# A change to a kernel

A Trainium2 kernel in raw Bass. Each change is traced through the code before it is run; then its result is given, and at the end why.

## The inputs

The reference program's inputs, by name, type and shape:

~~~text
L0_attn_x: float32 [16, 512, 256]
L0_attn_wq: float32 [256, 256]
L0_attn_bq: float32 [256]
L0_attn_wk: float32 [256, 256]
L0_attn_bk: float32 [256]
L0_attn_wv: float32 [256, 256]
L0_attn_bv: float32 [256]
L0_attn_wbeta: float32 [256, 16]
L0_attn_bbeta: float32 [16]
L0_attn_wo: float32 [256, 256]
L0_attn_bo: float32 [256]
L0_attn_w1: float32 [256, 1024]
L0_attn_b1: float32 [1024]
L0_attn_w2: float32 [1024, 256]
L0_attn_b2: float32 [256]
L0_attn_ln1_scale: float32 [256]
L0_attn_ln2_scale: float32 [256]
L0_ffn_weight: float32 [256, 256]
L0_ffn_disha: float32 [64, 256]
~~~

## The kernel

This version passes the check below. Parts that the changes do not touch are left out, as marked.

~~~python
from contextlib import ExitStack
import concourse.bass as bass
from concourse import mybir
F32 = mybir.dt.float32
F16 = mybir.dt.float16
ALU = mybir.AluOpType
ACT = mybir.ActivationFunctionType
P = 128
B, S, D, H, FF = 16, 512, 256, 16, 1024
E = D // H
C = 32
CHUNKS = S // C
G4 = 4
BG = B // G4
KT = D // P
MT = FF // P
Q4 = 4
HH = 2
# ... lines 19 to 22 left out
RH = G4 // 2
HN = RH * P
# ... lines 25 to 27 left out
class Rota:
# ... lines 29 to 33 left out
        for ph, fills in phases.items():
# ... lines 35 to 43 left out
    def bank(self, name):
        return self.banks[self.at[name][1]]
    def count(self, name, which, p):
        ph, b, before, _, _ = self.at[name]
# ... lines 48 to 51 left out
    def on_free(self, name, p):
        _, b, _, last, _ = self.at[name]
# ... lines 54 to 57 left out
    def on_act(self, name, p):
        return self.sems[1][self.at[name][1]], self.count(name, 1, p) + 1
# ... lines 60 to 73 left out
def gated_delta_block(nc, A):
    x, out = A["L0_attn_x"], A["out"]
    ctx = ExitStack()
    with ctx:
        def sb(name, shape, dt=F32):
            return ctx.enter_context(nc.sbuf_tensor(name, shape, dt))
        def sem(name):
            return ctx.enter_context(nc.semaphore(name))
# ... lines 82 to 99 left out
        w1 = sb("w1", [P, 2, KT, FF], F16)
# ... lines 101 to 118 left out
        ptmp = sb("ptmp", [P, KT, BG * HH, C])
# ... lines 120 to 149 left out
        ge = sb("ge", [P, 2, 2, HN])
        gg = sb("gg", [P, 2, MT, HN], F16)
        mv2, sdy, rdy = sb("mv2", [P, G4, 2]), sb("sdy", [P, G4]), sb("rdy", [P, G4])
        bn6d = sb("bn6d", [P, G4, 6])
        ps = [ctx.enter_context(nc.psum_tensor(f"ps{i}", [P, 512], F32)) for i in range(8)]
        state, ubank, xbank = ps[0], ps[1], [ps[2], ps[3]]
        w_loaded, setup_pool, setup_act = sem("w_loaded"), sem("setup_pool"), sem("setup_act")
        setup_dve, setup_pe = sem("setup_dve"), sem("setup_pe")
        x_loaded, stats_ready, sd1_ready = sem("x_loaded"), sem("stats_ready"), sem("sd1_ready")
        ms_ready, sd2_ready, hs_ready = sem("ms_ready"), sem("sd2_ready"), sem("hs_ready")
        rn_ready, knhi_ready = sem("rn_ready"), sem("knhi_ready")
        kn_split, kblk_ready, beta_ready = sem("kn_split"), sem("kblk_ready"), sem("beta_ready")
        phi_ready, p_ready = sem("phi_ready"), sem("p_ready")
        inv_ready = sem("inv_ready")
        sh_ready, sblk_ready, ksqs_done = sem("sh_ready"), sem("sblk_ready"), sem("ksqs_done")
        rj_ready, rh_ready, r_ready = sem("rj_ready"), sem("rh_ready"), sem("r_ready")
        thi_ready, tlo_ready = sem("thi_ready"), sem("tlo_ready")
        u_filled, uh_ready, ublk_ready = sem("u_filled"), sem("uh_ready"), sem("ublk_ready")
# ... lines 168 to 174 stand in the diff
        own, pown = Steps(), Steps()
        a_fills = [("hT0", "AV"), ("hT1", "AV"), ("k0", "A"), ("k1", "A"), ("q0", "AV"), ("q1", "AV"),
                   ("ks0", "A"), ("ks1", "A"), ("kr0", "V"), ("kr1", "V"), ("v0", "A"), ("v1", "A"), ("beta", "A")]
        a_fills += [(f"G{r}{g}", "AV") for r in range(G4) for g in range(KT)]
# ... lines 179 to 198 stand in the diff
            passes = ((0, 0), (0, 1), (1, 0))
            for n, (a, b) in enumerate(passes):
                ins = nc.tensor.matmul(out_, lh(a), rh(b), start=first and n == 0,
                                       stop=last and n == 2, skip_group_check=skip)
# ... lines 203 to 207 left out
        def sp_load_a(sp, c, first=False):
            if not first:
                sp.wait_ge(*ra.on_filled("hT1", c - 1))
            for b in range(BG):
                sp.dma_start(xa[b * C:(b + 1) * C, :, :], tokens(x, c, b)).then_inc(x_loaded, 16)
        def sp_load_d(sp, d, k):
            for b in range(BG):
                sp.dma_start(xd[b * C:(b + 1) * C, k, :, :], tokens(x, d, b)).then_inc(xd_loaded, 16)
        def sp_store(sp, d, k):
            sp.wait_ge(*rd.on_dve("ff0", d))
            sp.wait_ge(*rd.on_dve("ff1", d))
            for b in range(BG):
                sp.dma_start(tokens(out, d, b), xd[b * C:(b + 1) * C, k, :, :]).then_inc(out_stored, 16)
            sp.wait_ge(out_stored, d * (16 * BG) + 16 * BG)
            sp.sem_inc(xd_free, 1)
        def pe_turn(pe, a):
            for h in range(2):
                n = f"hT{h}"
                pe.wait_ge(hs_ready, a * G4 + (h + 1) * RH)
# ... lines 227 to 251 left out
        def pe_norms(pe, a):
            for g in range(KT):
                n = f"ks{g}"
                pe.wait_ge(*ra.on_act(f"k{g}", a))
# ... lines 256 to 260 left out
        def pe_norms_back(pe, a):
            for g in range(KT):
                n = f"kr{g}"
                pe.wait_ge(rn_ready, a * KT + g + 1)
                pe.wait_ge(*ra.on_free(n, a))
                for r in range(G4):
                    ins = nc.tensor.transpose(ra.bank(n)[:, r * P:(r + 1) * P], ksq[:, g, r * P:(r + 1) * P],
                                              ident[:, :])
                ins.then_inc(ra.filled(n), 1)
        def pe_gram(pe, a, r):
            pe.wait_ge(kblk_ready, a * G4 + r + 1)
            for g in range(KT):
                n = f"G{r}{g}"
                pe.wait_ge(*ra.on_free(n, a))
                for b in range(BG):
                    u = g * BG + b
                    ins = mm3(ra.bank(n)[:, b * P:(b + 1) * P],
# ... lines 278 to 287 stand in the diff
                for i in range(8):
                    for s in reversed(range(SEL)):
# ... lines 290 to 295 stand in the diff
            for s in reversed(range(SEL)):
                hp = slice(s * LN, (s + 1) * LN)
                ins = turn64(ra.bank("LB")[:, 0:R64], beta_j[hp, :], hp)
            ins.then_inc(ra.filled("LB"), 1)
        def pe_t(pe, c):
            pe.wait_ge(inv_ready, c + 1)
            for i8 in range(4):
                n = f"TF{i8}"
                pe.wait_ge(*rd.on_free(n, c))
                pe.sem_inc(pe_passed, 1)
                for i in range(8):
                    for s in reversed(range(SEL)):
                        hp = slice(s * LN, (s + 1) * LN)
                        ins = turn64(rd.bank(n)[:, i * LN:(i + 1) * LN],
                                     tl[hp, i8 * 8 + i, :, :].rearrange("p q m -> p (q m)"), hp)
                ins.then_inc(rd.filled(n), 1)
        def pe_ksqs(pe, c, k, r):
            pe.wait_ge(sblk_ready, c * G4 + r + 1)
            pe.wait_ge(o_ready, floor0(c * G4 + r - 1))
# ... lines 315 to 334 left out
        def pe_s_and_o(pe, c, k, r):
            pe.wait_ge(ublk_ready, c * G4 + r + 1)
            pe.wait_ge(p_ready, c * G4 + r + 1)
# ... lines 338 to 352 left out
        def add_row(out_, which):
            nc.tensor.matmul(out_, ones_row[:, :], bias_rows[:, 0, which, :], start=True, stop=False)
            nc.tensor.matmul(out_, ones_row[:, :], bias_rows[:, 1, which, :], start=False, stop=False)
        def pe_out_proj(pe, d, h):
            n = f"x1{h}"
            pe.wait_ge(o_ready, d * G4 + (h + 1) * RH)
# ... lines 359 to 365 left out
        def pe_turn_d(pe, d, tag, ready):
            for h in range(2):
                n = f"{tag}{h}"
                pe.wait_ge(ready, d * G4 + (h + 1) * RH)
                pe.wait_ge(*rd.on_free(n, d))
                for r in range(RH):
                    for t in range(KT):
                        s = (r * KT + t) * P
                        ins = nc.tensor.transpose(rd.bank(n)[:, s:s + P], x1[:, h * RH + r, t * P:(t + 1) * P],
                                                  ident[:, :])
                ins.then_inc(rd.filled(n), 1)
        def pe_w1(pe, d, h, fills):
            pe.wait_ge(*rd.on_dve(f"h1{h}", d))
            for m2 in fills:
                n = f"w1{h}{m2}"
                pe.wait_ge(*rd.on_free(n, d))
                for j in range(2):
                    m = m2 * 2 + j
                    for t in range(KT):
# ... lines 385 to 400 stand in the diff
                n = f"ff{h}"
                pe.wait_ge(*rd.on_dve(f"h2{h}", d))
                pe.wait_ge(*rd.on_free(n, d))
                for r in range(RH):
                    s = (h * RH + r) * P
                    for t in range(KT):
# ... lines 407 to 422 stand in the diff
                pe_beta(pe, c + 1)
                pe_gram(pe, c + 1, 0)
            if d:
                pe_turn_d(pe, c - 1, "h1", hs1_ready)
            if a:
                pe_gram(pe, c + 1, 1)
            if d:
                pe_w1(pe, c - 1, 0, [0])
            if a:
                pe_gram(pe, c + 1, 2)
            if d:
                pe_w1(pe, c - 1, 0, [1])
            if a:
                pe_gram(pe, c + 1, 3)
            if d:
                pe_w1(pe, c - 1, 0, [2])
            pe_ksqs(pe, c, k, 0)
# ... lines 440 to 475 stand in the diff
            return tile[:, z, :, h * HN:(h + 1) * HN].rearrange("p t (r n) -> p t r n", r=RH)
        def act_norm1(act, a):
# ... lines 478 to 531 left out
        def act_p_high(act, a, k, r):
            act.wait_ge(*ra.on_dve(f"G{r}0", a))
            act.wait_ge(*ra.on_dve(f"G{r}1", a))
            nc.scalar.activation(p_part(0, k, r), ptmp[:, :, :, :], ACT.Copy).then_inc(phi_ready, 1)
        def p_part(z, k, r):
            return pt[:, z, k, :, r * BG:(r + 1) * BG, :, :].rearrange("p g b h i -> p g (b h) i")
# ... lines 538 to 557 left out
        def act_t_blocks(act, c, r):
            act.wait_ge(u_filled, c * G4 + r)
            if r == 0:
                act.wait_ge(*rd.on_act("TF3", c))
            for q in range(Q4):
                ins = nc.scalar.activation(tblk[:, 0, :, q, :], tt[:, 0, r * UN:(r + 1) * UN, :], ACT.Copy,
                                           scale=quad_col[:, q:q + 1])
            ins.then_inc(thi_ready, 1)
        def act_r(act, c, r):
            act.wait_ge(rj_ready, c * G4 + r + 1)
            nc.scalar.activation(rr16[:, 0, r % 2, :, :], rj[:, :, :], ACT.Copy).then_inc(rh_ready, 1)
        def act_u(act, c, r):
            act.wait_ge(u_filled, c * G4 + r + 1)
            nc.scalar.activation(uc[:, r % 2, 0, :], ubank[:, 0:UN * E], ACT.Copy).then_inc(uh_ready, 1)
        def act_o(act, c, r, d):
            act.wait_ge(o_filled, c * G4 + r + 1)
            if d:
                act.wait_ge(*rd.on_filled(f"x1{r // RH}", c - 1))
            src = xbank[r % 2][:, :].rearrange("p (b g s) -> p g b s", b=BG, g=KT)[:, :, :, C:2 * C]
            dst = of[:, 0, r, :, :].rearrange("p g (b t) -> p g b t", b=BG)
            nc.scalar.activation(dst, src, ACT.Copy).then_inc(oh_ready, 1)
        def act_layer_norm(act, d, k):
            act.wait_ge(xd_loaded, d * (16 * BG) + 16 * BG)
            for r in range(G4):
                ins = nc.scalar.activation(x1[:, r, :], xd[:, k, r, :], ACT.Identity, bias=nmr[:, k, r:r + 1],
                                           scale=rsd[:, k, r:r + 1])
            ins.then_inc(lnx_ready, 1)
        def act_squares(act, d):
            for r in range(G4):
                act.wait_ge(*rd.on_dve(f"x1{r // RH}", d))
                nc.scalar.activation(ge[:, r // 2, r % 2, :], x1[:, r, :], ACT.Square,
                                     accum_out=ssq[:, r:r + 1]).then_inc(ssq_ready, 1)
            act.wait_ge(ssq_ready, (d + 1) * G4)
            nc.scalar.activation(sdr[:, :], ssq[:, :], ACT.Sqrt, bias=eps_rms[:, 0:1],
                                 scale=1.0 / D).then_inc(sdr_ready, 1)
        def act_turned_d(act, d, tag):
            for h in range(2):
                n = f"{tag}{h}"
                act.wait_ge(*rd.on_filled(n, d))
                nc.scalar.activation(col_halves(hd, 0, h), row_halves(rd.bank(n)),
                                     ACT.Copy).then_inc(rd.act_read(n), 1)
        def act_gelu(act, d, h, fills):
# ... lines 600 to 607 stand in the diff
                                         ACT.Gelu_apprx_tanh, bias=b1_cols[:, m:m + 1])
                    ins = nc.scalar.activation(gg[:, 0, m, :], rd.bank(n)[:, j * HN:(j + 1) * HN],
                                               ACT.Gelu_apprx_tanh, bias=b1_cols[:, m:m + 1])
                ins.then_inc(rd.act_read(n), 1)
# ... lines 612 to 624 stand in the diff
                act_squares(act, c - 1)
            if a:
# ... lines 627 to 629 left out
            if d:
                act_turned_d(act, c - 1, "h1")
# ... lines 632 to 648 left out
            act_r(act, c, 0)
# ... lines 650 to 653 left out
            act_r(act, c, 1)
            act_t(act, c)
            act_t_blocks(act, c, 0)
            act_u(act, c, 0)
            act_t_blocks(act, c, 1)
# ... lines 659 to 686 stand in the diff
                dve.wait_ge(lnx_ready, n - 1)
            V.tensor_copy(rsd[:, k, :], rstd[:, :])
# ... lines 689 to 691 left out
        def dve_norm1(dve, a):
            dve.wait_ge(x_loaded, a * (16 * BG) + 16 * BG)
            for r in range(G4):
                V.bn_stats(bn6[:, r, :], xa[:, r, :]).then_inc(dve_step, own.one())
            dve.wait_ge(dve_step, own.n)
            for r in range(G4):
                ins = V.bn_aggr(mv[:, r, :], bn6[:, r, :])
            ins.then_inc(stats_ready, 1)
# ... lines 700 to 708 left out
        def dve_norm3(dve, a):
            dve.wait_ge(sd2_ready, a + 1)
            V.reciprocal(rr[:, :], sd2[:, :]).then_inc(dve_step, own.one())
            dve.wait_ge(dve_step, own.n)
            V.tensor_tensor(rr[:, :], rr[:, :], rstd[:, :], ALU.mult).then_inc(dve_step, own.one())
            dve.wait_ge(dve_step, own.n)
            for r in range(G4):
                V.tensor_scalar(xa[:, r, :], xa[:, r, :], mv[:, r, 0:1], rr[:, r:r + 1],
                                ALU.subtract, ALU.mult).then_inc(hs_ready, 1)
        def dve_turned(dve, a):
            for h in range(2):
                n = f"hT{h}"
                dve.wait_ge(*ra.on_act(n, a))
                V.tensor_tensor(col_halves(hf, 1, h), row_halves(ra.bank(n)), col_halves(hf, 0, h),
                                ALU.subtract).then_inc(ra.dve_read(n), 1)
        def dve_queries(dve, a, k):
            for g in range(KT):
                n = f"q{g}"
                dve.wait_ge(*ra.on_act(n, a))
                V.scalar_tensor_tensor(out=kq[:, 1, k, 1, g, :], in0=ra.bank(n)[:, :],
                                       scalar=qkv_bias[:, 1, g:g + 1], in1=kq[:, 0, k, 1, g, :],
                                       op0=ALU.add, op1=ALU.subtract).then_inc(ra.dve_read(n), 1)
        def dve_norms(dve, a):
            for g in range(KT):
                dve.wait_ge(*ra.on_act(f"ks{g}", a))
# ... lines 734 to 740 left out
        def dve_beta(dve, a):
            dve.wait_ge(*ra.on_act("beta", a))
# ... lines 743 to 748 left out
        def dve_keys(dve, a):
            for g in range(KT):
                n = f"kr{g}"
                dve.wait_ge(*ra.on_filled(n, a))
                V.tensor_tensor(kraw[:, g, :], kraw[:, g, :], ra.bank(n)[:, :], ALU.mult).then_inc(ra.dve_read(n), 1)
        def dve_keys_low(dve, a, k):
            dve.wait_ge(knhi_ready, a * KT + KT)
            V.tensor_tensor(kq[:, 1, k, 0, :, :], kraw[:, :, :], kq[:, 0, k, 0, :, :],
                            ALU.subtract).then_inc(kn_split, 1)
            dve.wait_ge(kn_split, a + 1)
# ... lines 759 to 771 left out
        def dve_p_mask(dve, a, r):
            dve.wait_ge(p_ready, a * G4 + r)
            for g in range(KT):
                n = f"G{r}{g}"
                dve.wait_ge(*ra.on_act(n, a))
# ... lines 777 to 785 stand in the diff
            dve.wait_ge(dve_step, own.n)
        def dve_s_blocks(dve, c, r):
# ... lines 788 to 795 left out
        def dve_t(dve, c):
            for i8 in range(4):
                n = f"TF{i8}"
                dve.wait_ge(*rd.on_act(n, c))
                i8s = slice(i8 * 8, i8 * 8 + 8)
                V.tensor_tensor(tt[:, 1, :, i8s].rearrange("p l i -> p i l"),
                                rd.bank(n)[:, :].rearrange("p (i l) -> p i l", i=8),
                                tt[:, 0, :, i8s].rearrange("p l i -> p i l"), ALU.subtract).then_inc(rd.dve_read(n), 1)
# ... lines 804 to 811 left out
        def dve_r(dve, c, k, r):
            dve.wait_ge(ksqs_done, c * G4 + r + 1)
            src = xbank[r % 2][:, :].rearrange("p (b g s) -> p b g s", b=BG, g=KT)[:, :, :, 0:C]
            val = vf[:, k, :, r * P:(r + 1) * P].rearrange("p g (b t) -> p b g t", b=BG)
            V.tensor_tensor(rf[:, :, :].rearrange("p (b g) t -> p b g t", b=BG), val, src,
                            ALU.subtract).then_inc(dve_step, own.one())
            dve.wait_ge(dve_step, own.n)
            V.transpose(rj[:, :, :].rearrange("p u t -> p (u t)"),
                        rf[:, :, :].rearrange("p u t -> p (u t)")).then_inc(rj_ready, 1)
        def dve_r_low(dve, c, r):
            dve.wait_ge(rh_ready, c * G4 + r + 1)
            V.tensor_tensor(rr16[:, 1, r % 2, :, :], rj[:, :, :], rr16[:, 0, r % 2, :, :],
                            ALU.subtract).then_inc(r_ready, 1)
# ... lines 825 to 834 left out
        def dve_u(dve, c, r):
            dve.wait_ge(uh_ready, c * G4 + r + 1)
            V.tensor_tensor(uc[:, r % 2, 1, :], ubank[:, 0:UN * E], uc[:, r % 2, 0, :],
                            ALU.subtract).then_inc(dve_step, own.one())
# ... lines 839 to 844 left out
        def dve_o(dve, c, r):
# ... lines 846 to 848 left out
            V.tensor_tensor(dst[:, 1], src, dst[:, 0], ALU.subtract).then_inc(o_ready, 1)
        def dve_x1(dve, d, h):
# ... lines 851 to 853 left out
            rs = slice(h * RH, (h + 1) * RH)
            V.tensor_tensor(x1[:, rs, :], rd.bank(n)[:, :].rearrange("p (r d) -> p r d", r=RH), x1[:, rs, :],
# ... lines 856 to 866 left out
        def dve_turned_d(dve, d, tag):
            for h in range(2):
                n = f"{tag}{h}"
# ... lines 870 to 881 stand in the diff
            rs = slice(h * RH, (h + 1) * RH)
            V.tensor_tensor(xd[:, k, rs, :], rd.bank(n)[:, :].rearrange("p (r d) -> p r d", r=RH), xd[:, k, rs, :],
                            ALU.add).then_inc(rd.dve_read(n), 1)
            dve.wait_ge(*rd.on_dve(n, d))
            for r in range(h * RH, (h + 1) * RH):
                V.bn_stats(bn6d[:, r, :], xd[:, k, r, :]).then_inc(dve_step, own.one())
        def dve_y_stats(dve, d):
            dve.wait_ge(dve_step, own.n)
            for r in range(G4):
                ins = V.bn_aggr(mv2[:, r, :], bn6d[:, r, :])
            ins.then_inc(y_stats, 1)
        def dve_y_norm(dve, d, k):
            dve.wait_ge(sdy_ready, d + 1)
            V.reciprocal(rdy[:, :], sdy[:, :]).then_inc(dve_step, own.one())
            dve.wait_ge(dve_step, own.n)
            for r in range(G4):
                V.tensor_scalar(x1[:, r, :], xd[:, k, r, :], mv2[:, r, 0:1], rdy[:, r:r + 1],
                                ALU.subtract, ALU.mult).then_inc(hs2_ready, 1)
        def dve_out(dve, d, k):
            for h in range(2):
                n = f"ff{h}"
                dve.wait_ge(*rd.on_filled(n, d))
                rs = slice(h * RH, (h + 1) * RH)
                V.tensor_tensor(xd[:, k, rs, :], rd.bank(n)[:, :].rearrange("p (r d) -> p r d", r=RH), xd[:, k, rs, :],
                                ALU.add).then_inc(rd.dve_read(n), 1)
        def dve_a(dve, a, k, first=False):
            dve_norm1(dve, a)
            dve_norm2(dve, a)
            dve_norm3(dve, a)
# ... lines 911 to 914 left out
            dve_keys(dve, a)
            dve_beta(dve, a)
            dve_keys_low(dve, a, k)
# ... lines 918 to 939 stand in the diff
                dve_rms(dve, l)
            if a:
                dve_key_blocks(dve, n, 1 - k, 1)
                dve_p_mask(dve, n, 0)
# ... lines 944 to 974 stand in the diff
            dve_t(dve, c)
            dve_t_blocks(dve, c, 0)
# ... lines 977 to 1020 stand in the diff
                pool.wait_ge(*rd.on_filled("TF2", a - 1))
                pool.wait_ge(*rd.on_filled("TF3", a - 1))
            pool.wait_ge(*ra.on_act("LA3", a))
            pool.wait_ge(*ra.on_act("LA2", a))
            pool.wait_ge(*ra.on_act("LB", a))
# ... lines 1026 to 1036 left out
            for j in range(C - 1):
# ... lines 1038 to 1044 left out
                last = g.tensor_tensor(dst, dst, tmp, ALU.subtract)
                if j == C - 2:
                    last.then_inc(inv_ready, 1)
                else:
                    last.then_inc(pool_step, pown.one())
# ... lines 1050 to 1059 left out
        loads = [(w1_in, rows(A["L0_attn_w1"])), (w2_in, rows(A["L0_attn_w2"])),
# ... lines 1061 to 1063 left out
                 (dish[0:R64, :], A["L0_ffn_disha"]), (dish[R64:P, :], A["L0_ffn_disha"]),
                 (ln_cols[:, 0, :], A["L0_attn_ln1_scale"].rearrange("(t p) -> p t", p=P)),
                 (ln_cols[:, 1, :], A["L0_attn_ln2_scale"].rearrange("(t p) -> p t", p=P)),
                 (b1_cols[:, :], A["L0_attn_b1"].rearrange("(t p) -> p t", p=P)),
                 (bias_in[:, 0, :], A["L0_attn_bo"].rearrange("(a n) -> a n", a=1)),
                 (bias_in[:, 1, :], A["L0_attn_b2"].rearrange("(a n) -> a n", a=1))]
        for i, w in enumerate(("bk", "bq", "bv")):
            loads.append((qkv_bias[:, i, :], A[f"L0_attn_{w}"].rearrange("(t p) -> p t", p=P)))
        bb = A["L0_attn_bbeta"].rearrange("(g q h a) -> g q h a", g=KT, q=Q4, a=1)
# ... lines 1073 to 1075 left out
        def _(sp):
            for dst, src in loads:
                sp.dma_start(dst, src, allow_slow_non_contiguous=True).then_inc(w_loaded, 16)
            sp.wait_ge(setup_pool, 1)
            for dst, src in late:
                sp.dma_start(dst, src).then_inc(w_loaded, 16)
# ... lines 1082 to 1099 stand in the diff
            g.memset(beta_bias[:, :], 0.0).then_inc(setup_pool, 1)
            for t in (ident, quad_col, head_col, causal):
                t2 = t[:, :] if len(t.shape) == 2 else t[:, :, :]
                ins = g.memset(t2, 0.0 if t is ident else 1.0)
# ... lines 1104 to 1139 left out
            pool.wait_ge(setup_act, 1)
            pool.wait_ge(setup_dve, 3)
# ... lines 1142 to 1158 stand in the diff
            for w in range(3):
                nc.scalar.activation(wqkv[:, 0, w, :, :], sq_in[:, w], ACT.Copy)
# ... lines 1161 to 1164 left out
            nc.scalar.activation(w1[:, 0, :, :], w1_in, ACT.Copy)
# ... lines 1166 to 1177 left out
                act_p_high(act, 0, 0, r)
            act_lanes(act, 0)
# ... lines 1180 to 1193 stand in the diff
            act_gelu(act, last, 0, range(4))
            act_gelu(act, last, 1, range(4))
            act_norm_y(act, last)
            act_turned_d(act, last, "h2")
        @block.tensor
        def _(pe):
# ... lines 1200 to 1203 left out
            for t in range(KT):
                for o in range(KT):
                    ins = nc.tensor.transpose(ps[4][:, (t * KT + o) * P:(t * KT + o + 1) * P],
# ... lines 1207 to 1213 left out
            pe_norms_back(pe, 0)
            pe_project(pe, 0, "v")
# ... lines 1216 to 1238 stand in the diff
        def _(dve):
            dve.wait_ge(w_loaded, 16 * (len(loads) + len(late)))
# ... lines 1241 to 1255 left out
            for t in range(KT):
                ins = V.tensor_tensor(sq_in[:, 5, t, :], ps[4][:, t * D:(t + 1) * D], dish, ALU.add)
            ins.then_inc(setup_dve, 1)
            dve.wait_ge(setup_act, 1)
            for w in range(3):
                V.tensor_tensor(wqkv[:, 1, w, :, :], sq_in[:, w], wqkv[:, 0, w, :, :], ALU.subtract)
            V.tensor_tensor(wo[:, 1, :, :], sq_in[:, 3], wo[:, 0, :, :], ALU.subtract)
            V.tensor_tensor(wffn[:, 1, :, :], sq_in[:, 5], wffn[:, 0, :, :], ALU.subtract)
            V.tensor_tensor(bias_rows[:, 1, :, :], bias_in[:, :, :], bias_rows[:, 0, :, :], ALU.subtract)
            V.tensor_tensor(wbeta[:, 1, :, :], wb_pad, wbeta[:, 0, :, :], ALU.subtract)
            V.tensor_tensor(w1[:, 1, :, :], w1_in, w1[:, 0, :, :], ALU.subtract)
            V.tensor_tensor(w2[:, 1, :, :], w2_in, w2[:, 0, :, :], ALU.subtract).then_inc(setup_dve, 1)
            dve_a(dve, 0, 0, True)
            dve_norm1(dve, 1)
# ... lines 1270 to 1297 stand in the diff
            dve_turned_d(dve, last, "h2")
            dve_out(dve, last, 1)
# ... lines 1300 to 1317 left out
~~~

## The check

Each version is built for the chip and then run in the instruction-level simulator with its race detector on. The run must end, and the outputs must be finite and agree with the reference within bounds. A version can fail by a data race, a semaphore race, a deadlock, NaN or inf, wrong values, a read of memory that it has not written, or a refusal by the build. The simulator fills memory that was never written with NaN and refuses most reads of bytes that still belong to an earlier tile.

## Change 1, to the kernel above

~~~diff
--- before.py
+++ after.py
@@ -168,7 +168,8 @@
         ds_done, o_filled, oh_ready, o_ready = sem("ds_done"), sem("o_filled"), sem("oh_ready"), sem("o_ready")
         xd_loaded, lnx_ready, ssq_ready = sem("xd_loaded"), sem("lnx_ready"), sem("ssq_ready")
         sdr_ready, hs1_ready = sem("sdr_ready"), sem("hs1_ready")
-        gl_ready, y_stats, sdy_ready = sem("gl_ready"), sem("y_stats"), sem("sdy_ready")
+        gl_ready = [sem("gl_ready0"), sem("gl_ready1")]
+        y_stats, sdy_ready = sem("y_stats"), sem("sdy_ready")
         hs2_ready, out_stored, xd_free = sem("hs2_ready"), sem("out_stored"), sem("xd_free")
         dve_step, pool_step = sem("dve_step"), sem("pool_step")
         pe_passed = sem("pe_passed")
@@ -179,20 +180,26 @@
         a_fills += [(f"LA{i}", "A") for i in range(4)] + [("LB", "A")]
         d1_fills = [("x10", "V"), ("x11", "V"), ("h10", "AV"), ("h11", "AV")] + [(f"w10{m}", "A") for m in range(4)]
         t_fills = [(f"TF{i}", "AV") for i in range(4)]
-        d2_fills = [("w20", "V")] + [(f"w11{m}", "A") for m in range(4)] + [("w21", "V"), ("h20", "AV"), ("h21", "AV"),
-                                                           ("ff0", "V"), ("ff1", "V")]
+        d2_fills = [("w20", "V")] + [(f"w11{m}", "A") for m in range(4)] + [("w21", "V")]
+        d3_fills = [("h20", "AV"), ("h21", "AV"), ("ff0", "V"), ("ff1", "V")]
         def rota(tag, banks, phases, done):
             return Rota(banks, *[[sem(f"{tag}{w}{i}") for i in range(len(banks))]
                                  for w in ("_filled", "_act_read", "_dve_read")], phases, done)
         def floor0(v):
             return max(v, 0) if type(v) is int else v
+        def capped(v, top):
+            return min(v, top) if type(v) is int else v
         def before_cd(ph, c):
+            if ph == "D3":
+                return [("D3", c), ("D1", capped(c + 1, CHUNKS)), ("T", capped(c + 2, CHUNKS)),
+                        ("D2", capped(c + 1, CHUNKS))]
+            if ph == "D1":
+                return [("D3", c), ("D1", c), ("T", capped(c + 1, CHUNKS)), ("D2", c)]
             if ph == "T":
-                return [("D1", c), ("T", c), ("D2", floor0(c - 1))]
-            t = c + (1 if ph == "D1" else 2)
-            return [("D1", c + (ph == "D2")), ("T", min(t, CHUNKS) if type(t) is int else t), ("D2", c)]
+                return [("D3", floor0(c - 1)), ("D1", c), ("T", c), ("D2", floor0(c - 1))]
+            return [("D3", c), ("D1", c + 1), ("T", capped(c + 2, CHUNKS)), ("D2", c)]
         ra = rota("a", [ps[4], ps[5]], {"A": a_fills}, lambda ph, c: [("A", c)])
-        rd = rota("d", [ps[6], ps[7]], {"D1": d1_fills, "T": t_fills, "D2": d2_fills}, before_cd)
+        rd = rota("d", [ps[6], ps[7]], {"D3": d3_fills, "D1": d1_fills, "T": t_fills, "D2": d2_fills}, before_cd)
         def tokens(ap, c, b):
             return ap.rearrange("(r b) t d -> b t r d", b=BG)[b, bass.ds(c * C, C), :, :]
         def mm3(out_, lh, rh, first, last=True, skip=False):
@@ -278,10 +285,10 @@
                               lambda z: kblk[:, z, u, :, :].rearrange("p q t -> p (q t)"),
                               lambda z: kqm[:, z, u, :, :, :].rearrange("p h a t -> p (h a t)"), True)
                 ins.then_inc(ra.filled(n), 1)
-        def pe_lanes(pe, a):
+        def pe_lanes(pe, a, fills):
             pe.wait_ge(*ra.on_act(f"G{G4 - 1}{KT - 1}", a))
             pe.wait_ge(*ra.on_act(f"G{G4 - 1}{KT - 2}", a))
-            for i8 in range(4):
+            for i8 in fills:
                 n = f"LA{i8}"
                 pe.wait_ge(*ra.on_free(n, a))
                 pe.sem_inc(pe_passed, 1)
@@ -290,6 +297,7 @@
                         hp = slice(s * LN, (s + 1) * LN)
                         ins = turn64(ra.bank(n)[:, i * R64:(i + 1) * R64], gram[hp, :, i8 * 8 + i], hp)
                 ins.then_inc(ra.filled(n), 1)
+        def pe_lanes_beta(pe, a):
             pe.wait_ge(beta_ready, a + 1)
             pe.wait_ge(*ra.on_free("LB", a))
             pe.sem_inc(pe_passed, 1)
@@ -385,16 +393,17 @@
                         ins = mm3(rd.bank(n)[:, j * HN:(j + 1) * HN], lambda z: w1[:, z, t, m * P:(m + 1) * P],
                                   lambda z: hd[:, z, t, h * HN:(h + 1) * HN], t == 0, t == KT - 1)
                 ins.then_inc(rd.filled(n), 1)
-        def pe_w2(pe, d, h, r):
+        def pe_w2(pe, d, h, r, half):
             n = f"w2{h}"
-            if r == 0:
+            if r == 0 and half == 0:
                 pe.wait_ge(*rd.on_free(n, d))
-                pe.wait_ge(gl_ready, d * MT + (h + 1) * 4)
-            add_row(rd.bank(n)[:, r * D:(r + 1) * D], 1)
-            for m in range(MT):
+                pe.wait_ge(gl_ready[h], d * 4 + 4)
+            if half == 0:
+                add_row(rd.bank(n)[:, r * D:(r + 1) * D], 1)
+            for m in range(half * MT // 2, (half + 1) * MT // 2):
                 ins = mm3(rd.bank(n)[:, r * D:(r + 1) * D], lambda z: gg[:, z, m, r * P:(r + 1) * P],
                           lambda z: w2[:, z, m, :], False, m == MT - 1)
-            if r == RH - 1:
+            if r == RH - 1 and half == 1:
                 ins.then_inc(rd.filled(n), 1)
         def pe_ffn(pe, d):
             for h in range(2):
@@ -407,16 +416,20 @@
                         ins = mm3(rd.bank(n)[:, r * D:(r + 1) * D], lambda z: hd[:, z, t, s:s + P],
                                   lambda z: wffn[:, z, t, :], t == 0, t == KT - 1)
                 ins.then_inc(rd.filled(n), 1)
-        def pe_chunk(pe, c, k, t=True, a=True, d=True):
+        def pe_chunk(pe, c, k, t=True, a=True, d=True, o=True):
             if a:
                 pe_project(pe, c + 1, "k")
                 pe_project(pe, c + 1, "q")
+            if o:
+                pe_turn_d(pe, c - 2, "h2", hs2_ready)
+            if a:
                 pe_norms(pe, c + 1)
+            if o:
+                pe_ffn(pe, c - 2)
+            if a:
+                pe_norms_back(pe, c + 1)
             if d:
                 pe_out_proj(pe, c - 1, 0)
-            if a:
-                pe_norms_back(pe, c + 1)
-            if d:
                 pe_out_proj(pe, c - 1, 1)
             if a:
                 pe_project(pe, c + 1, "v")
@@ -440,36 +453,42 @@
             if d:
                 pe_w1(pe, c - 1, 0, [3])
             if a:
-                pe_lanes(pe, c + 1)
+                pe_lanes(pe, c + 1, [0, 1])
             pe_ksqs(pe, c, k, 1)
+            if a:
+                pe_lanes(pe, c + 1, [2, 3])
+                pe_lanes_beta(pe, c + 1)
             pe_t(pe, c)
             if d:
-                pe_w2(pe, c - 1, 0, 0)
+                pe_w2(pe, c - 1, 0, 0, 0)
             pe_u(pe, c, 0)
             if d:
-                pe_w2(pe, c - 1, 0, 1)
+                pe_w2(pe, c - 1, 0, 0, 1)
             pe_s_and_o(pe, c, k, 0)
             pe_u(pe, c, 1)
             if d:
-                pe_w1(pe, c - 1, 1, [0, 1])
+                pe_w2(pe, c - 1, 0, 1, 0)
             pe_ksqs(pe, c, k, 2)
             if d:
-                pe_w1(pe, c - 1, 1, [2, 3])
+                pe_w2(pe, c - 1, 0, 1, 1)
             pe_s_and_o(pe, c, k, 1)
             pe_u(pe, c, 2)
             if d:
-                pe_w2(pe, c - 1, 1, 0)
+                pe_w1(pe, c - 1, 1, [0, 1])
             pe_ksqs(pe, c, k, 3)
+            if d:
+                pe_w1(pe, c - 1, 1, [2, 3])
             pe_s_and_o(pe, c, k, 2)
             pe_u(pe, c, 3)
             if d:
-                pe_w2(pe, c - 1, 1, 1)
+                pe_w2(pe, c - 1, 1, 0, 0)
+                pe_w2(pe, c - 1, 1, 0, 1)
             pe_s_and_o(pe, c, k, 3)
             if t:
                 pe_turn(pe, c + 2)
             if d:
-                pe_turn_d(pe, c - 1, "h2", hs2_ready)
-                pe_ffn(pe, c - 1)
+                pe_w2(pe, c - 1, 1, 1, 0)
+                pe_w2(pe, c - 1, 1, 1, 1)
         def row_halves(bank):
             return bank[:, :].rearrange("p (r t n) -> p t r n", r=RH, t=KT)
         def col_halves(tile, z, h):
@@ -600,8 +619,10 @@
             for m2 in fills:
                 n = f"w1{h}{m2}"
                 act.wait_ge(*rd.on_filled(n, d))
-                if h or m2 >= 2:
-                    act.wait_ge(gl_ready, d * MT + h * 4 + m2 - 1)
+                if m2 >= 2:
+                    act.wait_ge(gl_ready[h], d * 4 + m2 - 1)
+                elif h:
+                    act.wait_ge(gl_ready[0], d * 4 + m2 + 3)
                 for j in range(2):
                     m = m2 * 2 + j
                     nc.scalar.activation(ge[:, m2 % 2, j, :], rd.bank(n)[:, j * HN:(j + 1) * HN],
@@ -612,13 +633,17 @@
         def act_norm_y(act, d):
             act.wait_ge(y_stats, d + 1)
             nc.scalar.activation(sdy[:, :], mv2[:, :, 1], ACT.Sqrt, bias=eps_ln[:, 0:1]).then_inc(sdy_ready, 1)
-        def act_chunk(act, c, k, t=True, a=True, d=True):
+        def act_chunk(act, c, k, t=True, a=True, d=True, o=True):
             act_state(act, c)
-            if d:
-                act_layer_norm(act, c - 1, 1 - k)
             if a:
                 act_keys(act, c + 1)
                 act_queries(act, c + 1, 1 - k)
+            if o:
+                act_norm_y(act, c - 2)
+                act_turned_d(act, c - 2, "h2")
+            if d:
+                act_layer_norm(act, c - 1, 1 - k)
+            if a:
                 act_norms(act, c + 1)
                 act_keys_high(act, c + 1, 1 - k)
             if d:
@@ -659,28 +684,24 @@
             act_o(act, c, 0, d)
             act_u(act, c, 1)
             act_t_blocks(act, c, 2)
+            act_r(act, c, 2)
+            act_o(act, c, 1, d)
+            act_u(act, c, 2)
+            act_t_blocks(act, c, 3)
             if d:
                 act_gelu(act, c - 1, 1, [0, 1])
-            act_r(act, c, 2)
+            act_r(act, c, 3)
             if d:
                 act_gelu(act, c - 1, 1, [2, 3])
             if t:
                 act_norm1(act, c + 2)
-            act_o(act, c, 1, d)
-            act_u(act, c, 2)
-            act_t_blocks(act, c, 3)
-            act_r(act, c, 3)
+            act_o(act, c, 2, d)
+            act_u(act, c, 3)
             if t:
                 act_norm2(act, c + 2)
-            act_o(act, c, 2, d)
-            act_u(act, c, 3)
-            if d:
-                act_norm_y(act, c - 1)
             act_o(act, c, 3, d)
             if t:
                 act_turned(act, c + 2)
-            if d:
-                act_turned_d(act, c - 1, "h2")
         V = nc.vector
         def dve_keep_norm(dve, n, k, d):
             if d:
@@ -777,9 +798,6 @@
                 src = ra.bank(n)[:, :].rearrange("p (u s) -> p u s", s=2 * C)[:, :, C:2 * C]
                 V.tensor_tensor(ptmp[:, g, :, :], src, causal[:, :].unsqueeze(1).to_broadcast([P, BG * HH, C]),
                                 ALU.mult).then_inc(ra.dve_read(n), 1)
-        def dve_p_low(dve, a, k, r):
-            dve.wait_ge(phi_ready, a * G4 + r + 1)
-            V.tensor_tensor(p_part(1, k, r), ptmp[:, :, :, :], p_part(0, k, r), ALU.subtract).then_inc(p_ready, 1)
         def dve_state(dve, c):
             dve.wait_ge(sh_ready, c + 1)
             V.tensor_tensor(st[:, 1, :], state[:, :], st[:, 0, :], ALU.subtract).then_inc(dve_step, own.one())
@@ -870,12 +888,12 @@
                 dve.wait_ge(*rd.on_act(n, d))
                 V.tensor_tensor(col_halves(hd, 1, h), row_halves(rd.bank(n)), col_halves(hd, 0, h),
                                 ALU.subtract).then_inc(rd.dve_read(n), 1)
-        def dve_gelu(dve, d, h, fills):
+        def dve_gelu(dve, d, fills):
             for m2 in fills:
-                dve.wait_ge(*rd.on_act(f"w1{h}{m2}", d))
+                dve.wait_ge(*rd.on_act(f"w11{m2}", d))
                 ms2 = slice(m2 * 2, m2 * 2 + 2)
                 V.tensor_tensor(gg[:, 1, ms2, :], ge[:, m2 % 2, :, :], gg[:, 0, ms2, :],
-                                ALU.subtract).then_inc(gl_ready, 1)
+                                ALU.subtract).then_inc(gl_ready[1], 1)
         def dve_y(dve, d, k, h):
             n = f"w2{h}"
             dve.wait_ge(*rd.on_filled(n, d))
@@ -918,22 +936,28 @@
             for r in range(G4):
                 dve_key_blocks(dve, a, k, r, first)
                 dve_p_mask(dve, a, r)
-                dve_p_low(dve, a, k, r)
-        def dve_chunk(dve, c, k, t=True, a=True, d=True):
+        def dve_chunk(dve, c, k, t=True, a=True, d=True, o=True):
             n, l = c + 1, c - 1
             dve_state(dve, c)
             dve_s_blocks(dve, c, 0)
+            if o:
+                dve_y_norm(dve, c - 2, k)
             if a:
                 dve_queries(dve, n, 1 - k)
                 dve_norms(dve, n)
+            if o:
+                dve_turned_d(dve, c - 2, "h2")
+            if a:
+                dve_keys(dve, n)
             if d:
                 dve_x1(dve, l, 0)
             if a:
-                dve_keys(dve, n)
+                dve_keys_low(dve, n, 1 - k)
+            if o:
+                dve_out(dve, c - 2, k)
             if d:
                 dve_x1(dve, l, 1)
             if a:
-                dve_keys_low(dve, n, 1 - k)
                 dve_key_blocks(dve, n, 1 - k, 0)
             if d:
                 dve_residual(dve, l, 1 - k)
@@ -944,31 +968,16 @@
             if d:
                 dve_turned_d(dve, l, "h1")
             if a:
-                dve_p_low(dve, n, 1 - k, 0)
                 dve_key_blocks(dve, n, 1 - k, 2)
                 dve_p_mask(dve, n, 1)
-            if d:
-                dve_gelu(dve, l, 0, [0])
-            if a:
-                dve_p_low(dve, n, 1 - k, 1)
                 dve_key_blocks(dve, n, 1 - k, 3)
                 dve_p_mask(dve, n, 2)
-            if d:
-                dve_gelu(dve, l, 0, [1])
-            if a:
-                dve_p_low(dve, n, 1 - k, 2)
                 dve_keep_norm(dve, n, 1 - k, d)
                 dve_beta(dve, n)
                 dve_p_mask(dve, n, 3)
-            if d:
-                dve_gelu(dve, l, 0, [2])
-            if a:
-                dve_p_low(dve, n, 1 - k, 3)
             dve_r(dve, c, k, 0)
             dve_r_low(dve, c, 0)
             dve_s_blocks(dve, c, 1)
-            if d:
-                dve_gelu(dve, l, 0, [3])
             dve_kj(dve, c, k, 0)
             dve_r(dve, c, k, 1)
             dve_r_low(dve, c, 1)
@@ -977,44 +986,57 @@
             dve_s_blocks(dve, c, 2)
             dve_u(dve, c, 0)
             dve_t_blocks(dve, c, 1)
-            if d:
-                dve_y(dve, l, 1 - k, 0)
             dve_kj(dve, c, k, 1)
             dve_o(dve, c, 0)
             dve_u(dve, c, 1)
             dve_t_blocks(dve, c, 2)
-            if d:
-                dve_gelu(dve, l, 1, [0, 1])
             dve_r(dve, c, k, 2)
             dve_r_low(dve, c, 2)
             dve_s_blocks(dve, c, 3)
             if d:
-                dve_gelu(dve, l, 1, [2, 3])
-            if t:
-                dve_norm1(dve, c + 2)
+                dve_y(dve, l, 1 - k, 0)
             dve_kj(dve, c, k, 2)
             dve_o(dve, c, 1)
             dve_u(dve, c, 2)
             dve_t_blocks(dve, c, 3)
+            if d:
+                dve_gelu(dve, l, [0, 1])
+            if t:
+                dve_norm1(dve, c + 2)
+            dve_r(dve, c, k, 3)
+            dve_r_low(dve, c, 3)
+            if d:
+                dve_gelu(dve, l, [2, 3])
             if t:
                 dve_norm2(dve, c + 2)
-            dve_r(dve, c, k, 3)
-            dve_r_low(dve, c, 3)
-            if t:
-                dve_norm3(dve, c + 2)
             dve_kj(dve, c, k, 3)
             dve_o(dve, c, 2)
             dve_u(dve, c, 3)
-            if d:
-                dve_y(dve, l, 1 - k, 1)
-                dve_y_stats(dve, l)
-                dve_y_norm(dve, l, 1 - k)
+            if t:
+                dve_norm3(dve, c + 2)
             dve_o(dve, c, 3)
             if t:
                 dve_turned(dve, c + 2)
             if d:
-                dve_turned_d(dve, l, "h2")
-                dve_out(dve, l, 1 - k)
+                dve_y(dve, l, 1 - k, 1)
+                dve_y_stats(dve, l)
+        def pool_p_low(pool, a, k, r):
+            pool.wait_ge(phi_ready, a * G4 + r + 1)
+            nc.gpsimd.tensor_tensor(p_part(1, k, r), ptmp[:, :, :, :], p_part(0, k, r),
+                                    ALU.subtract).then_inc(p_ready, 1)
+        def pool_gelu(pool, d, m2):
+            pool.wait_ge(*rd.on_act(f"w10{m2}", d))
+            ms2 = slice(m2 * 2, m2 * 2 + 2)
+            nc.gpsimd.tensor_tensor(gg[:, 1, ms2, :], ge[:, m2 % 2, :, :], gg[:, 0, ms2, :],
+                                    ALU.subtract).then_inc(gl_ready[0], 1)
+        def pool_chunk(pool, c, k, a=True, d=True):
+            for r in range(G4):
+                if a:
+                    pool_p_low(pool, c + 1, 1 - k, r)
+                if d:
+                    pool_gelu(pool, c - 1, r)
+            if a:
+                pool_inverse(pool, c + 1)
         def pool_inverse(pool, a, first=False):
             g = nc.gpsimd
             if not first:
@@ -1082,18 +1104,18 @@
             sp_load_a(sp, 0, True)
             sp_load_a(sp, 1)
             sp_load_d(sp, 0, 0)
+            sp_load_d(sp, 1, 1)
             sp_load_a(sp, 2)
+            sp_load_a(sp, 3)
             with sp.Fori(1, CHUNKS // 2 - 1) as p:
-                for c, k in ((p * 2 - 1, 1), (p * 2, 0)):
+                for c, k in ((p * 2, 0), (p * 2 + 1, 1)):
+                    sp_store(sp, c - 2, k)
                     sp_load_d(sp, c, k)
                     sp_load_a(sp, c + 2)
-                    sp_store(sp, c - 1, 1 - k)
-            for c in range(CHUNKS - 3, CHUNKS + 1):
+            for c in range(CHUNKS - 2, CHUNKS + 2):
+                sp_store(sp, c - 2, c % 2)
                 if c < CHUNKS:
                     sp_load_d(sp, c, c % 2)
-                if c + 2 < CHUNKS:
-                    sp_load_a(sp, c + 2)
-                sp_store(sp, c - 1, 1 - c % 2)
         @block.gpsimd
         def _(pool):
             g = nc.gpsimd
@@ -1142,17 +1164,24 @@
             pool.wait_ge(pool_step, pown.n)
             pool.sem_clear(pool_step)
             pown.n = 0
+            for r in range(G4):
+                pool_p_low(pool, 0, 0, r)
             pool_inverse(pool, 0, True)
-            pool_inverse(pool, 1)
+            pool_chunk(pool, 0, 0, d=False)
+            pool_chunk(pool, 1, 1)
             pool.wait_ge(pool_step, pown.n)
             pool.sem_clear(pool_step)
             pown.n = 0
-            with pool.Fori(1, CHUNKS // 2) as p:
-                pool_inverse(pool, p * 2)
-                pool_inverse(pool, p * 2 + 1)
+            with pool.Fori(1, CHUNKS // 2 - 1) as p:
+                pool_chunk(pool, p * 2, 0)
+                pool_chunk(pool, p * 2 + 1, 1)
                 pool.wait_ge(pool_step, pown.n)
                 pool.sem_clear(pool_step)
                 pown.n = 0
+            pool_chunk(pool, CHUNKS - 2, 0)
+            pool_chunk(pool, CHUNKS - 1, 1, a=False)
+            for m2 in range(4):
+                pool_gelu(pool, CHUNKS - 1, m2)
         @block.scalar
         def _(act):
             act.wait_ge(setup_dve, 2)
@@ -1180,14 +1209,16 @@
             act_norm1(act, 1)
             act_norm2(act, 1)
             act_turned(act, 1)
-            act_chunk(act, 0, 0, d=False)
+            act_chunk(act, 0, 0, d=False, o=False)
+            act_chunk(act, 1, 1, o=False)
             with act.Fori(1, CHUNKS // 2 - 1) as p:
-                act_chunk(act, p * 2 - 1, 1)
                 act_chunk(act, p * 2, 0)
-            act_chunk(act, CHUNKS - 3, 1)
+                act_chunk(act, p * 2 + 1, 1)
             act_chunk(act, CHUNKS - 2, 0, t=False)
             act_chunk(act, CHUNKS - 1, 1, t=False, a=False)
             last = CHUNKS - 1
+            act_norm_y(act, last - 1)
+            act_turned_d(act, last - 1, "h2")
             act_layer_norm(act, last, 1)
             act_squares(act, last)
             act_turned_d(act, last, "h1")
@@ -1216,23 +1247,27 @@
             pe_beta(pe, 0)
             for r in range(G4):
                 pe_gram(pe, 0, r)
-            pe_lanes(pe, 0)
+            pe_lanes(pe, 0, range(4))
+            pe_lanes_beta(pe, 0)
             pe_turn(pe, 1)
-            pe_chunk(pe, 0, 0, d=False)
+            pe_chunk(pe, 0, 0, d=False, o=False)
+            pe_chunk(pe, 1, 1, o=False)
             with pe.Fori(1, CHUNKS // 2 - 1) as p:
-                pe_chunk(pe, p * 2 - 1, 1)
                 pe_chunk(pe, p * 2, 0)
-            pe_chunk(pe, CHUNKS - 3, 1)
+                pe_chunk(pe, p * 2 + 1, 1)
             pe_chunk(pe, CHUNKS - 2, 0, t=False)
             pe_chunk(pe, CHUNKS - 1, 1, t=False, a=False)
             last = CHUNKS - 1
+            pe_turn_d(pe, last - 1, "h2", hs2_ready)
+            pe_ffn(pe, last - 1)
             pe_out_proj(pe, last, 0)
             pe_out_proj(pe, last, 1)
             pe_turn_d(pe, last, "h1", hs1_ready)
             for h in range(2):
                 pe_w1(pe, last, h, range(4))
-                pe_w2(pe, last, h, 0)
-                pe_w2(pe, last, h, 1)
+                for r in range(RH):
+                    pe_w2(pe, last, h, r, 0)
+                    pe_w2(pe, last, h, r, 1)
             pe_turn_d(pe, last, "h2", hs2_ready)
             pe_ffn(pe, last)
         @block.vector
@@ -1270,28 +1305,30 @@
             dve_norm2(dve, 1)
             dve_norm3(dve, 1)
             dve_turned(dve, 1)
-            dve_chunk(dve, 0, 0, d=False)
+            dve_chunk(dve, 0, 0, d=False, o=False)
+            dve_chunk(dve, 1, 1, o=False)
             dve.wait_ge(dve_step, own.n)
             dve.sem_clear(dve_step)
             own.n = 0
             with dve.Fori(1, CHUNKS // 2 - 1) as p:
-                dve_chunk(dve, p * 2 - 1, 1)
                 dve_chunk(dve, p * 2, 0)
+                dve_chunk(dve, p * 2 + 1, 1)
                 dve.wait_ge(dve_step, own.n)
                 dve.sem_clear(dve_step)
                 own.n = 0
-            dve_chunk(dve, CHUNKS - 3, 1)
             dve_chunk(dve, CHUNKS - 2, 0, t=False)
             dve_chunk(dve, CHUNKS - 1, 1, t=False, a=False)
             last = CHUNKS - 1
+            dve_y_norm(dve, last - 1, 0)
+            dve_turned_d(dve, last - 1, "h2")
+            dve_out(dve, last - 1, 0)
             dve_x1(dve, last, 0)
             dve_x1(dve, last, 1)
             dve_residual(dve, last, 1)
             dve_rms(dve, last)
             dve_turned_d(dve, last, "h1")
-            dve_gelu(dve, last, 0, range(4))
             dve_y(dve, last, 1, 0)
-            dve_gelu(dve, last, 1, range(4))
+            dve_gelu(dve, last, range(4))
             dve_y(dve, last, 1, 1)
             dve_y_stats(dve, last)
             dve_y_norm(dve, last, 1)
~~~

### Trace

1. Hunks in order.
 - `gl_ready` becomes two semaphores.
 - Phase D3 (`h20,h21,ff0,ff1`) is split from D2, and `before_cd` is rewritten for banks ps[6], ps[7].
 - `pe_lanes` takes fills, and `pe_lanes_beta` is separated.
 - `pe_w2` works in halves.
 - `pe_chunk` gains `o`: h2 turn and ffn of chunk c-2 run early, before `pe_out_proj`; w2/w1 are respread.
 - `act_gelu` waits are re-aimed; `act_chunk` is reordered.
 - `dve_p_low` and the h=0 gelu subtraction move to gpsimd (`ptmp`, `pt`, `ge`, `gg`).
 - `dve_chunk` is reordered.
 - `pool_chunk` is added.
 - The sp loop, pool, act, pe and dve drivers use pairs (2p, 2p+1) with an epilogue.

2. Does `before_cd` count completed phases correctly? In chunk c the PE order is D3(c-2), D1(c-1), T(c), D2(c-1).
 - D3(0) runs in chunk 2: D3 0, D1 1, T 2, D2 1. Chunks 0 and 1 held T twice, D1 once, D2 once. It agrees.
 - D1(7) runs in chunk 8: D3 7, D1 7, T 8, D2 7. It agrees.
 - T(0): D3 `floor0(-1)` = 0, D2 0. It agrees.
 - Epilogue D3(15): D1 16, T min(17,16)=16, D2 16. It agrees.

3. Can `gl_ready` meet the wrong increment? Only pool increments `[0]` and only DVE `[1]`, four times each per d. For h=1, m2=0 ACT waits `gl_ready[0]` >= 4d+3, which is the m2=2 subtraction, the last reader of `ge[:,0]` in h=0; m2=1 waits 4d+4. For m2>=2, `d*4+m2-1` covers m2-2. Each `ge` half is released by its own reader.

4. Is `gg` overwritten while PE reads it? PE issues all four `pe_w2(..., 0, ...)` pieces before `pe_w1(..., 1, [0, 1])`. ACT writes h=1 after `on_filled("w110")`, and the Trainium skill's TensorE page says matmuls start and complete in program order. The reads are over by then.

5. Is the pool's work legal and ordered? `ptmp`, `pt`, `ge` and `gg` come from `sb`, so no PSUM operand reaches gpsimd, which the skill's PSUM page forbids. `pool_p_low` waits `phi_ready`; ACT raised it after both G masks, so `ptmp` is written. DVE's next `p_mask` waits `p_ready` >= 4a+r, so `ptmp` is not overwritten early.

6. Does the pool queue block the Gram chain? For chunk c, pool takes p_low 0, gelu 0, p_low 1, gelu 1, and so on. `p_mask(n,2)` needs p_low 1, behind gelu 0, which needs w100; PE issues w1 [0] before `pe_gram` 2. `p_mask(n,3)` needs p_low 2, behind gelu 1, and w1 [1] precedes gram 3. That printed order has no cycle; ACT's portion there is left out.

7. Now the D banks at the D3 to D1 boundary. `rd` has two banks. The fills h20, h21, ff0, ff1, x10, x11 follow each other. The allotment inside `Rota` is left out, but two banks taken in turn give h20, ff0, x10 in ps[6] and h21, ff1, x11 in ps[7]. PE in chunk c runs `pe_turn_d(pe, c - 2, "h2", hs2_ready)`, `pe_ffn(pe, c - 2)`, then `pe_out_proj(pe, c - 1, 0)`. So x10 reuses a bank that an ff fill has just occupied, and it may start only when that ff has been read. ff is a "V" fill, so its reader is DVE's `dve_out`.

8. DVE order in chunk c, with `o` and `d` set: `dve_turned_d(dve, c - 2, "h2")`, `dve_keys`, `dve_x1(dve, l, 0)`, `dve_keys_low`, `dve_out(dve, c - 2, k)`, `dve_x1(dve, l, 1)`. Thus `dve_x1(l, 0)`, the reader of x10, stands before the read of both ff0 and ff1. Question: does x10 really have to wait for ff0?

9. Counting DVE reads of ps[6] before D1(1), in chunk 2:
 - D3(0): h20, ff0 = 2.
 - D1(0): x10, h10 = 2.
 - T(0) and T(1): TF0, TF2 each = 4.
 - D2(0): w20 = 1.

 The sum is 9. What DVE has done on reaching `dve_x1(1, 0)` in chunk 2 is D1(0) 2, T 4, D2(0) 1 and h20 1, which is 8. The ninth is `dve_out`'s read of ff0, two calls later on the same queue.

10. Following both sides: PE stands at x10's free wait for 9 with the semaphore at 8. DVE stands at x10's filled wait, which only that PE fill can raise. The wait lines of `pe_out_proj` and `dve_x1` are among the omitted ones; `pe_w1`, `pe_ffn` and `pe_turn_d` print `pe.wait_ge(*rd.on_free(n, d))`, and `dve_out` prints `dve.wait_ge(*rd.on_filled(n, d))`. `dve_x1` reads `rd.bank(n)`, so it needs x10 filled. The skill's PSUM page says the VectorE queue is strict FIFO, so `dve_out` cannot overtake.

11. Could another allotment save it? ff0 and ff1 are consecutive in a two-bank rota, so they take both banks, and both are read only in `dve_out`. Whichever bank x10 takes, its release lies behind `dve_x1(l, 0)`. Could earlier chunks hide it? Chunks 0 and 1 pass `o=False`, so chunk 1 has no D3, and D1(0) follows T(0), already read. Chunk 2, the first trip of `Fori`, is the first with `o=True` and meets the cycle.

12. Remaining places.
 - In the epilogue, `dve_out(dve, last - 1, 0)` precedes `dve_x1(dve, last, 0)`, the workable order, but it is reached only after chunk 2.
 - sp: `sp_store(c-2)` finishes before `sp_load_d(c)` into the same k slot, and the last call stores 15 with k=1.
 - `dve_y_norm(dve, c - 2, k)` uses k of parity c, as c-2 does.
 - `dve_step` clears follow a full count.

13. Weighing: counters, gelu hand-over and pool operands hold as far as they are printed. The x10/ff0 cycle depends on queue order, not timing, so it should occur on every schedule at chunk 2, before any chunk's output is stored. The forecast is a hang: DVE waits for x10, PE waits for ff0 to be read by DVE. The remaining doubt is the omitted wait lines.

Verdict before the run: it deadlocks (chance of passing: 4 in 100).

### Result

The version deadlocked.

~~~text
DeadlockException: Deadlock detected!
simulate(): machine quiescent with 48 timeline(s) still parked — deadlock:
  core 0 I-12265: parked on SemWait { wait: SyncWait { sync_type: semaphore, id: 155, ant_name: Some("d_filled0"), wait_mode: sem_ge_reg, wait_value: None, wait_reg: Some("DVE_tmp_12262") }, receive_overhead_ns: 7 }
  core 0 I-134: parked on SemWait { wait: SyncWait { sync_type: semaphore, id: 159, ant_name: Some("d_dve_read0"), wait_mode: sem_ge_reg, wait_value: None, wait_reg: Some("SP_tmp_131") }, receive_overhead_ns: 0 }
  core 0 I-1916: parked on SemWait { wait: SyncWait { sync_type: semaphore, id: 159, ant_name: Some("d_dve_read0"), wait_mode: sem_ge_reg, wait_value: None, wait_reg: Some("Activation_tmp_1913") }, receive_overhead_ns: 8 }
[cut]
~~~

## Trying a fix

Steps 9 and 10 found it: I-12265, by its register on DVE, waits on d_filled0 (155), x10's fill; SP's I-134 waits on d_dve_read0 (159). The list is cut. A repair must put `dve_out(dve, c - 2, k)` before `dve_x1(dve, l, 0)`, as the epilogue does.

~~~diff
--- before.py
+++ after.py
@@ -950,10 +950,10 @@
             if a:
                 dve_keys(dve, n)
-            if d:
-                dve_x1(dve, l, 0)
-            if a:
-                dve_keys_low(dve, n, 1 - k)
             if o:
                 dve_out(dve, c - 2, k)
+            if d:
+                dve_x1(dve, l, 0)
+            if a:
+                dve_keys_low(dve, n, 1 - k)
             if d:
                 dve_x1(dve, l, 1)
~~~

`pe_ffn` needs only the h2 reads, which DVE has already done, and it precedes `pe_norms_back` and `pe_out_proj`. So ff0 and ff1 arrive, DVE frees both banks, and x10 can start. No count changes. The remaining risk is a fault behind the hang: the two early `sp_load_d` calls share `xd_loaded`, and the left-out part of `act_chunk` must suit the pool order. Passing is more likely than not. Chance of passing: 77 in 100.

The patched version passed the check.

The pass confirms that the order of `dve_out` and `dve_x1` was the fault, and shows no second one in the simulator; the version was not run on a chip. The patch cures: only DVE's queue order changes, with no wait or count added. In exchange `dve_keys_low` now stands behind `dve_out`; `dve_x1(dve, l, 0)` could not have completed ahead of it in any case. The word "must" in the try is too strong, because PE's order could be changed instead. Moving `pe_ffn` behind both `pe_out_proj` calls would need the fills of `rd` reordered, and `dve_out` placed behind `dve_x1(dve, l, 1)`, since ff1 would then reuse the bank that x11 had filled.

## Why change 1 failed

On banks taken in turn, each queue has to read a fill before it waits for the fill that reuses the bank. The rule comes from the code's queue orders, with the Trainium skill's PSUM page giving VectorE as strict FIFO.

Before the change, `dve_out` stood at the end of the chunk, before the next chunk's `dve_x1`.

A chip would hang too (not run); the skill's hang page lists unsatisfiable waits as a cause.

The trace in hindsight. The forecast was right, and by the real cause. Steps 7 to 10 decided it: fill order on PE against read order on DVE. The count of 9 reads against 8 in step 9 holds when recounted.

Steps 7 and 9 rested on the allotment in `Rota`, and step 10 on the wait lines of `pe_out_proj` and `dve_x1`, all left out. The parks on `d_filled0` and `d_dve_read0` support both, though the message names no fill.

Step 6 left ACT's portion open; the patched version's pass shows no deadlock there in the simulator. The trace named no second fault.

To carry over. When work of an older chunk is moved ahead of fills on shared PSUM banks, compare the fill order on PE with the read order on each reading engine. A reader queued behind the consumer of the fill that reuses its bank closes a cycle.
